# A change to a kernel

A Trainium2 kernel in raw Bass. Each change is traced through the code before it is run; then its result is given, and at the end why.

## The inputs

From the reference program:

~~~python
kernel_name = 'mk_decoder_preln_d1_seqx_r4_7cb0f6'
~~~

The reference program's inputs, by name, type and shape:

~~~text
x: float32 [2, 1024, 256]
ctx_768: float32 [2, 77, 192]
L0_attn_Wq: float32 [256, 256]
L0_attn_bq: float32 [256]
L0_attn_Wk: float32 [256, 256]
L0_attn_bk: float32 [256]
L0_attn_Wv: float32 [256, 256]
L0_attn_bv: float32 [256]
L0_attn_Wo: float32 [256, 256]
L0_attn_bo: float32 [256]
L0_attn_Wrf: float32 [1, 16, 16, 64]
L0_xattn_Wq: float32 [256, 256]
L0_xattn_bq: float32 [256]
L0_xattn_Wk: float32 [192, 256]
L0_xattn_bk: float32 [256]
L0_xattn_Wv: float32 [192, 256]
L0_xattn_bv: float32 [256]
L0_xattn_Wo: float32 [256, 256]
L0_xattn_bo: float32 [256]
L0_ffn_w_q: float32 [256, 512]
L0_ffn_w_k: float32 [256, 512]
L0_ffn_w_gate: float32 [256, 64]
L0_ffn_value_experts: float32 [8, 8, 256, 64]
L0_ffn_output_experts: float32 [8, 8, 64, 256]
~~~

## The kernel

This version passes the check below. Parts that the changes do not touch are left out, as marked.

~~~python
import concourse.bass as bass
from concourse import mybir
from contextlib import ExitStack
def decoder_layer(nc: bass.Bass, d, out: bass.AP):
    fp32 = mybir.dt.float32
    fp32r = mybir.dt.float32r
    bf16 = mybir.dt.bfloat16
    u32 = mybir.dt.uint32
    ALU = mybir.AluOpType
    ACT = mybir.ActivationFunctionType
    AX = mybir.AxisListType
    ACROSS_MAX = bass.bass_isa.ReduceOp.max
    P = 128
    B, S, D = d["x"].shape
    TT = S // P
    CH = 512
    NC = S // CH
    TC = CH // P
    DA = D // P
    HALF = P // 2
    H1, HD1, NF = 16, 16, 64
    V1W = HD1 + 1
    PAIRS1 = H1 // 2
    WIN = 3 * 2 * V1W
    FIRST_SUMS = H1 // 2 + 2
    EPS_LN = 1e-5
    H2, HD2 = 8, 32
    DCP, SKV = d["ctxT"].shape[0], d["ctxT"].shape[2] // B
# ... lines 29 to 37 left out
    PAIRS3 = H3 // 2
    SCALE3 = float(HD3) ** -0.5
    HK = H3 * HD3
    G = H3 * E3
    BLOCKS = [(c, j) for c in range(NC) for j in range(TC * (c + 1))]
    NB = len(BLOCKS)
    NEP = E3 * PAIRS3
    RING = 3
    SLOTS = 2
    MASKS = 4
    FOLD = S // P
    SUMMED = [(0, 0), (0, 1), (0, 2), (1, 0), (1, 1), (1, 2), (0, 3), (1, 3)]
    SUMMED += [(e, p) for e in range(2, E3) for p in range(PAIRS3)]
    STEP_OF = {at: n for n, at in enumerate(SUMMED)}
    GW = G + H3
    ctx = ExitStack()
    with ctx:
        def sb(name, shape, dt=fp32):
            return ctx.enter_context(nc.sbuf_tensor(name, shape, dt))
        X = sb("X", [P, B, TT, D])
# ... lines 58 to 89 left out
        REGION = 15636
        region = sb("region", [P, REGION])
        at = [0]
        def view(words):
            v = region[:, at[0]:at[0] + words]
            at[0] += words
            assert at[0] <= REGION, at
            return v
# ... lines 98 to 130 left out
        PT = view(RING * 2 * CH).rearrange("p (n h s) -> p n h s", n=RING, h=2)
        after = at[0]
# ... lines 133 to 150 left out
        k_hi, k_lo, q_hi, q_lo = ([sb(f"{n}{i}", [P, S], fp32r) for i in range(2)]
                                  for n in ("k_hi", "k_lo", "q_hi", "q_lo"))
        o_lo = lambda p: (wide_hi, wide_lo)[p // 2][:, p % 2, :]
        gb = sb("gb", [P, S])
        hot_T = gb[0:G, :].bitcast(bf16)[:, 0:S]
        gate_T = gb[G:GW, :]
        hot_rows = nc.dram_tensor("hot_rows", (B, G, S), bf16, kind="Internal").ap()
        gate_rows = nc.dram_tensor("gate_rows", (B, H3, S), fp32, kind="Internal").ap()
        den_rows = nc.dram_tensor("den_rows", (B, H3, S), fp32, kind="Internal").ap()
        scale_rows = nc.dram_tensor("scale_rows", (B, H3, S), fp32, kind="Internal").ap()
        halves_kept = nc.dram_tensor("halves_kept", (2 * E3, 2, P, 4 * D), fp32, kind="Internal").ap()
        ps = ctx.enter_context(nc.psum_tensor("ps", [P, 8, CH], fp32))
        ROUNDS = [[(1, 0), (5, 1)], [(4, 0)], [(5, 0)], [(6, 0)], [(4, 1), (6, 1)], [(7, 0)], [(7, 1)],
                  [(0, 0), (2, 0)], [(3, 0)]]
        NR = len(ROUNDS)
        PER = dict(
            var_ready=3 * TT, rstd_ready=3 * TT, shift_ready=3 * TT, ve_ready=3 * TT, xn_ready=3 * TT, xnT_ps=3 * TT, xT_ready=3 * TT, bias_added=2 * TT,
            k_ps=2 * NC, k_sb=2 * NC, q_ps=2 * NC, q_sb=2 * NC, v_ps=TT, v_sb=TT, kk_sb=1, kk_ps=1,
            fk_ps=TT, mk_ready=DA * TT, fk_sub=TT, e_ready=TT, ak_top_ready=1, k_max_ready=1, ak_ready=1, w_ready=1, wv_ready=2, v_ones=2,
            n_ps=2, n_sb=1, nT_ps=1, n_blk=6, za_ps=1, n_ready=3,
            f_ps=2 * TT, top_ready=2 * TT * DA, f_sub=2 * TT, f_exp=2 * TT, fT_ps=2 * TT, fT_sb=2 * TT,
            num_ps=2 * TT, cx_ready=2 * TT, cxT_ps=2 * TT, cxT_sb=2 * TT, y_ps=2 * TT,
            q2_ps=2 * NC, q2_sb=2 * NC,
            gate_ps=NC, gate_exp=NC, g_ready=NC, gT_ps=1, gT_a=1,
            val_ps=TT * E3, val_a=TT, val_v=TT * (E3 - 1), v3_ready=TT + 1,
            qk_ps=PAIRS3 * 2 * NC, qk_hi=PAIRS3 * 2 * NC, qk_lo=PAIRS3 * 2 * NC,
            s_ps=PAIRS3 * NR, s_max=PAIRS3 * NR, tile_max=PAIRS3, mxT_ps=PAIRS3, m_row=PAIRS3 * NC,
            st_ps=PAIRS3 * NB, pt_ready=PAIRS3 * NB, av_used=PAIRS3 * NB, added=PAIRS3 * (NB - NC), added_b=NB - NC,
            den_ps=PAIRS3 * NC, den_sb=PAIRS3 * NC, o_sb=PAIRS3 * NC, dc_ready=PAIRS3,
            oT_ready=PAIRS3 * NC, o_round=PAIRS3 * NC, o_lo_ready=PAIRS3 * NC,
            mo_hi_ready=NEP, mo_lo_ready=NEP,
            x_lo=TT, windows_clear=1, piece_hi=2 * E3, piece_lo=2 * E3, mo_used=NEP, bank_full=TC - 1, out_ready=TC,
        )
        sem = {n: ctx.enter_context(nc.semaphore(n)) for n in PER}
        (const_in, cols_in, rows_in, kv_in, side_in, halves_in, wk_in, shift_made, x_next, front_in, later_in, w3_in, expert_in,
         v2_placed, stored, cleared, blocks_clear, casts, w3_hi, w3_lo, c2k_ps, c2v_ps, c2k_sb, c2v_sb, dve_step) = (
            ctx.enter_context(nc.semaphore(n)) for n in (
                "const_in", "cols_in", "rows_in", "kv_in", "side_in", "halves_in", "wk_in", "shift_made", "x_next", "front_in", "later_in",
                "w3_in", "expert_in", "v2_placed", "stored", "cleared", "blocks_clear", "casts", "w3_hi", "w3_lo",
                "c2k_ps", "c2v_ps", "c2k_sb", "c2v_sb", "dve_step"))
        rows_kept, gates_in, den_kept, den_in, scale_kept, gc_in = (
            ctx.enter_context(nc.semaphore(n)) for n in (
                "rows_kept", "gates_in", "den_kept", "den_in", "scale_kept", "gc_in"))
        x_in = [ctx.enter_context(nc.semaphore(f"x_in{i}")) for i in range(TT // 2)]
        mask_in = [ctx.enter_context(nc.semaphore(f"mask_in{i}")) for i in range(MASKS)]
        piece_kept, piece_in, last_in = ([ctx.enter_context(nc.semaphore(f"{n}{i}")) for i in range(SLOTS)]
                                         for n in ("piece_kept", "piece_in", "last_in"))
        block = ctx.enter_context(nc.Block())
        def until(eng, name, b, k):
            if b * PER[name] + k > 0:
                eng.wait_ge(sem[name], b * PER[name] + k)
        SETUP = 1
        LOADS_KV, LOADS_SIDE, LOADS_HALVES, LOADS_FRONT, LOADS_LATER = 3, 1, 8, 3, 4
        N1_RUNS = [(0, 1, 0), (1, PAIRS1 - 1, 2 * V1W), (PAIRS1 - 1, PAIRS1, 4 * V1W)]
        PIECES = 2 * E3
        V2_RUNS = [(h, max(h * SKV, c * P), min((h + 1) * SKV, (c + 1) * P), c)
                   for c in range(K2C) for h in range(FIRST2[c], FIRST2[c] + HEADS2[c])]
        FIRST_OF = [sum(TC * (k + 1) for k in range(c)) for c in range(NC)]
        ENDS = [sum(TC * (k + 1) for k in range(c + 1)) for c in range(NC)]
        RINGED = [u for u in range(NB) if u not in FIRST_OF]
        ORDER = [*range(E3), *range(E3 + SLOTS, PIECES), *range(E3, E3 + SLOTS)]
        PIECES_AT = {(0, 2): 8, (0, 6): 9, (0, 10): 10, (1, 2): 11, (1, 6): 12, (1, 10): 13, (2, 2): 14, (2, 6): 15}
        PARTS = [(p, c) for p in range(PAIRS3) for c in range(NC)]
        ROUND_AT = {(2, 8): 0, (2, 10): 1, (3, 2): 2, (3, 4): 3}
        SCALED_AFTER, NORMALISED_AFTER = 2, 5
        MASKS_AHEAD = SCALED_AFTER + 1
        MASKED_AT = {5: 0, 6: 1}
        STATS_AT = {3 * t + 6: t for t in range(TT)}
        APPLY_AT = {3 * t + 8: t for t in range(TT)}
        TURN_AT = {3 * t + 9: t for t in range(TT)}
        SQUARES_AT = {1: range(0, 2), 2: range(2, 6), 5: range(6, 10), 6: range(10, 14), 7: range(14, 16)}
        QUERIES_AT = {3: (0,), 4: (1,), 7: (2, 3)}
        OFFSET = (0, 10)
        VALUES_AT = OFFSET[1] + TT + 1
        LAST = VALUES_AT + TT
        GATES_AT, GATE_BANK = (VALUES_AT + 2, VALUES_AT + 5), (6, 5)
        PROJECT = [(1, 0), (0, 0), (1, 1), (0, 1)]
        PROJECT_AT = {16: 0, 18: 1, 20: 2, 22: 3}
        ROUNDS_AT = {26: (0, 1), 32: (2, 3), 38: (4, 5), 44: (6, 7), 50: (8,)}
        MAX_ROW_AT = 53
        SUMS_AT = {4: 1, 8: 0}
        ROUND_AHEAD = {3: 1, 5: 3, 7: 5, 9: 7}
        ROUND_BEHIND = {2: 0, 4: 2, 6: 4, 8: 6, 10: 8}
        COMBINED_AT = 6
        NORMALISED_AT = {(2, 0): 0, (3, 0): 1, (3, 9): 2}
        BY_SCALAR = 5
        max_at = lambda t, c: t if t < TC else t + TC * c
        width_of = lambda t, c: min(CH, (t + 1) * P - c * CH)
        def row_bank(b, a, t):
            return 7 if a else 3 if b else 4 + t % 2
        def round_bank(p, m):
            return 4 if p == 0 and m % 2 else 6
        def sums_bank(p, c):
            return 0 if (p, c) == (PAIRS3 - 1, NC - 1) else 4 + c
        def due(s, lag):
            return [(a, s - OFFSET[a] - lag) for a in range(2) if 0 <= s - OFFSET[a] - lag < TT]
        def piece_used(eng, b, q, p=PAIRS3 - 1):
            if q < E3:
                until(eng, "val_ps", b, (q + 1) * TT)
            else:
                until(eng, "mo_used", b, STEP_OF[q - E3, p] + 1)
        def piece_here(eng, b, q, last):
            if b == 0 and q < E3 + SLOTS:
                until(eng, "piece_lo", 0, ORDER.index(q) + 1)
            else:
                fetched = 32 * ((b * PIECES + q - E3 - SLOTS) // SLOTS + 1)
                eng.wait_ge((last_in if last else piece_in)[q % SLOTS], fetched)
        @block.sync
        def _(sp):
            xv = d["x"].rearrange("b (t p) e -> b p t e", p=P)
            ov = out.rearrange("b (t p) e -> b p t e", p=P)
            for i in range(TT // 2):
                sp.dma_start(X[:, 0, 2 * i:2 * i + 2, :], xv[0, :, 2 * i:2 * i + 2, :]).then_inc(x_in[i], 16)
                if i == 0:
                    sp.dma_start(const[:, :], d["const"]).then_inc(const_in, 16)
            for w, n in ((W2k, "W2k"), (W2v, "W2v"), (ctxT, "ctxT")):
                sp.dma_start(w, d[n]).then_inc(kv_in, 16)
            sp.dma_start(WkT[:, :, :], d["WkT"]).then_inc(wk_in, 16)
            sp.dma_start(cols[:, :], d["cols"]).then_inc(cols_in, 16)
            sp.dma_start(bv2, d["bv2"]).then_inc(side_in, 16)
            for i in range(2):
                part = slice(i * HALF, (i + 1) * HALF)
                for k in range(2):
                    to = slice(k * HALF, (k + 1) * HALF)
                    sp.dma_start(side_f[to, 0, i, :], d["const"][part, 0:P]).then_inc(halves_in, 16)
                    sp.dma_start(side_f[to, 1:3, i, :], d["neg_f"][part]).then_inc(halves_in, 16)
            sp.dma_start(rows[:, :, :], d["rows"]).then_inc(rows_in, 16)
            for w, n in ((W0, "W0"), (WvT, "WvT"), (WqT, "WqT")):
                sp.dma_start(w[:, :, :], d[n]).then_inc(front_in, 16)
            for w, n in ((WoT, "WoT"), (W2q, "W2q"), (W2o, "W2o"), (Wg, "Wg")):
                sp.dma_start(w[:, :, :], d[n]).then_inc(later_in, 16)
            sp.dma_start(expert[:, :], d["W3q"]).then_inc(w3_in, 16)
            sp.dma_start(X[:, 1, :, :], xv[1]).then_inc(x_next, 16)
            sp.wait_ge(blocks_clear, 2)
            sp.wait_ge(c2v_sb, B)
            for h, r0, r1, c in V2_RUNS:
                w0 = (h - FIRST2[c]) * V2W
                sp.dma_start(vblk[r0 - c * P:r1 - c * P, :, c, w0:w0 + V2W],
                             v2[r0 - h * SKV:r1 - h * SKV, :, h, :]).then_inc(v2_placed, 16)
            sp.wait_ge(w3_lo, 1)
            sp.dma_start(expert[:, :], d["W3k"]).then_inc(w3_in, 16)
            sp.wait_ge(w3_lo, 2)
            def keep_rows(b):
                until(sp, "gT_a", b, 1)
                sp.dma_start(hot_rows[b], hot_T).then_inc(rows_kept, 16)
                sp.dma_start(gate_rows[b], gate_T).then_inc(rows_kept, 16)
            def fetch_piece(b, q, last):
                cs = slice((PAIRS3 - 1) * D, PAIRS3 * D) if last else slice(0, (PAIRS3 - 1) * D)
                for half, w in enumerate((expert_hi, expert_lo)):
                    sp.dma_start(w[:, q % SLOTS, cs].bitcast(fp32), halves_kept[q, half, :, cs]
                                 ).then_inc((last_in if last else piece_in)[q % SLOTS], 16)
            def fetch_whole(b, q):
                for last in (False, True):
                    fetch_piece(b, q, last)
            def fetch_mask(b, n):
                e, p = SUMMED[n]
                for i in range(2):
                    row = (2 * p + i) * E3 + e
                    sp.dma_start(masks[i * HALF:(i + 1) * HALF, n % MASKS, :],
                                 hot_rows[b, row:row + 1, :].broadcast_to([HALF, S])
                                 ).then_inc(mask_in[n % MASKS], 16)
            def load_piece(k):
                q = ORDER[k]
                sp.dma_start(expert[:, :], d["value_experts" if q < E3 else "output_experts"][:, q % E3, :]
                             ).then_inc(expert_in, 16)
            def keep_piece(k):
                until(sp, "piece_lo", 0, k + 1)
                if k + 1 < PIECES:
                    load_piece(k + 1)
                for half, w in enumerate((expert_hi, expert_lo)):
                    sp.dma_start(halves_kept[ORDER[k], half], w[:, k % SLOTS, :].bitcast(fp32)
                                 ).then_inc(piece_kept[k % SLOTS], 16)
            def spread_sums(b, p):
                until(sp, "den_sb", b, NC * (p + 1))
                for i in range(2):
                    sp.dma_start(den_rows[b, 2 * p + i:2 * p + i + 1, :], den[i * HALF:i * HALF + 1, :]
                                 ).then_inc(den_kept, 16)
                if p == 0:
                    sp.wait_ge(rows_kept, 32 * (b + 1))
                    sp.dma_start(gc, gate_rows[b].rearrange("h (p e) -> p h e", e=FOLD)).then_inc(gc_in, 16)
                sp.wait_ge(den_kept, 32 * (b * PAIRS3 + p + 1))
                sp.dma_start(dc, den_rows[b, 2 * p:2 * p + 2, :].rearrange("h (p e) -> p h e", e=FOLD)
                             ).then_inc(den_in, 16)
            def spread_scales(b, p):
                until(sp, "dc_ready", b, p + 1)
                sp.dma_start(scale_rows[b, 2 * p:2 * p + 2, :].rearrange("h (p e) -> p h e", e=FOLD), dc
                             ).then_inc(scale_kept, 16)
                until(sp, "oT_ready", b, NC * p)
                sp.wait_ge(scale_kept, 16 * (b * PAIRS3 + p + 1))
                for i in range(2):
                    sp.dma_start(gb[i * HALF:(i + 1) * HALF, :],
                                 scale_rows[b, 2 * p + i:2 * p + i + 1, :].broadcast_to([HALF, S])
                                 ).then_inc(gates_in, 16)
# ... lines 344 to 372 left out
                def next_mask(n):
                    until(sp, "mo_lo_ready", b, n + 1)
                    fetch_mask(b, n + MASKS)
# ... lines 376 to 399 left out
        def _(pool):
            cleared_so_far = [0]
            def clear(what, value):
                pool.memset(what, value).then_inc(cleared, 1)
                cleared_so_far[0] += 1
                pool.wait_ge(cleared, cleared_so_far[0])
            clear(minus_half[:, :], -0.5)
            def piece_low(b, q):
                g = b * PIECES + q
                until(pool, "piece_hi", b, q + 1)
                pool.tensor_tensor(expert_lo[:, g % SLOTS, :], expert[:, :],
                                   expert_hi[:, g % SLOTS, :].bitcast(fp32), ALU.subtract
                                   ).then_inc(sem["piece_lo"], 1)
                until(pool, "piece_lo", b, q + 1)
            for b in range(B):
# ... lines 415 to 428 left out
                def add_bias(b, a, t):
                    until(pool, "xn_ready", b, a * TT + t + 1)
                    if b + a + t == 0:
                        pool.wait_ge(rows_in, 16)
                    pool.tensor_tensor(X[:, b, t, :], X[:, b, t, :], rows[:, 1 + a, :],
                                       ALU.add).then_inc(sem["bias_added"], 1)
                    until(pool, "bias_added", b, a * TT + t + 1)
                def norm_step(b, a, s):
                    if s < TT:
                        rstd_of(b, a, s)
                    if s and a < 2:
                        add_bias(b, a, s - 1)
# ... lines 441 to 457 left out
                if b == 0:
                    for t in range(0, TT, 2):
                        rstd_of_two(t)
                    for t in range(TT):
                        add_bias(b, 0, t)
                until(pool, "oT_ready", b, 0)
                pool.memset(N1w, 0.0).then_inc(sem["windows_clear"], 1)
                until(pool, "windows_clear", b, 1)
# ... lines 466 to 491 left out
                def outputs_low(k):
                    p, c = PARTS[k]
                    cs = slice(c * CH, (c + 1) * CH)
                    until(pool, "o_round", b, k + 1)
                    pool.tensor_tensor(o_lo(p)[:, cs], oT[:, p, cs], o_lo(p)[:, cs].bitcast(fp32),
                                       ALU.subtract).then_inc(sem["o_lo_ready"], 1)
                    until(pool, "o_lo_ready", b, k + 1)
                def add_up(p, u):
                    c, j = BLOCKS[u]
                    lo, k = max(0, j - TC * c) * P, p * len(RINGED) + RINGED.index(u)
                    heads = slice(0, 2 if p < PAIRS3 - 1 else 1)
                    until(pool, "pt_ready", b, p * NB + u + 1)
                    if j == 1:
                        until(pool, "av_used", b, p * NB + FIRST_OF[c] + 1)
                    pool.tensor_tensor(acc(c)[:, heads, lo:CH], acc(c)[:, heads, lo:CH],
                                       PT[:, k % RING, heads, lo:CH], ALU.add).then_inc(sem["added"], 1)
                    until(pool, "added", b, k + 1)
                for p in range(PAIRS3):
                    for u in range(NB):
                        if u in RINGED:
                            add_up(p, u)
                        if b == 0 and (p, u) in PIECES_AT:
                            piece_low(b, PIECES_AT[p, u])
                        if (p, u) in ROUND_AT:
                            outputs_low(ROUND_AT[p, u])
                for k in range(len(ROUND_AT), len(PARTS)):
                    outputs_low(k)
                for n in range(NEP):
# ... lines 520 to 524 left out
        def _(act):
            def copy(dst, src, name):
                act.activation(dst, src, ACT.Copy).then_inc(sem[name], 1)
            def norm_apply(b, a, t):
                i, idx = t % 4, a * TT + t
                until(act, "shift_ready", b, idx + 1)
                if idx >= 2:
                    until(act, "xnT_ps", b, idx - 1)
                act.activation(xn[:, t % 2, :], X[:, b, t, :], ACT.Identity, bias=shift[:, i, 0:1],
                               scale=rstd[:, i, 0:1]).then_inc(sem["xn_ready"], 1)
            def norm_evac(b, a, t):
                until(act, "xnT_ps", b, a * TT + t + 1)
                if a == 2:
                    act.activation(wide_hi[:, :, t * P:(t + 1) * P],
                                   ps[:, 7, 0:D].rearrange("p (a s) -> p a s", a=DA), ACT.Copy)
                copy(xT[:, :, t * P:(t + 1) * P],
                     ps[:, row_bank(b, a, t), 0:D].rearrange("p (a s) -> p a s", a=DA), "xT_ready")
            def biased(dst, n, bank, col, ready, name, b):
                c, half = n // 2, n % 2
                until(act, ready, b, n + 1)
                act.activation(dst[:, half, c * CH:(c + 1) * CH], ps[:, bank + n % 2, :], ACT.Identity,
                               bias=cols[:, col + half:col + half + 1]).then_inc(sem[name], 1)
            def piece_high(b, q):
                g = b * PIECES + q
                act.wait_ge(expert_in, 16 * (g + 1))
                if SLOTS <= q < E3 + SLOTS:
                    piece_used(act, b, q - SLOTS)
                if q >= SLOTS:
                    act.wait_ge(piece_kept[q % SLOTS], 32 * (q // SLOTS))
                copy(expert_hi[:, g % SLOTS, :], expert[:, :], "piece_hi")
# ... lines 555 to 574 left out
            for b in range(B):
# ... lines 576 to 595 left out
                def gates(c):
                    until(act, "gate_ps", b, c + 1)
                    act.activation(g3[:, c * TC:(c + 1) * TC].rearrange("p t h e -> p (t h e)"),
                                   ps[:, GATE_BANK[c], 0:TC * G], ACT.Exp, scale=-1.0).then_inc(sem["gate_exp"], 1)
                def features_exp(a, t):
                    wide, scale = (H1 * NF, 1.0) if a == 0 else (K2, SCALE2)
                    until(act, "f_sub", b, a * TT + t + 1)
                    act.activation(phi[:, t % 2, 0:wide], phi[:, t % 2, 0:wide], ACT.Exp,
                                   scale=scale).then_inc(sem["f_exp"], 1)
# ... lines 605 to 644 left out
                def projected_high(p, n):
                    (which, c), i = PROJECT[n], p % 2
                    until(act, "qk_ps", b, p * 2 * NC + n + 1)
                    if p >= 2:
                        until(act, "st_ps", b, (p - 1) * NB)
                    dst = (q_hi, k_hi)[which][i]
                    act.activation(dst[:, c * CH:(c + 1) * CH], ps[:, 6 + n % 2, :], ACT.Copy,
                                   scale=(SCALE3, 1.0)[which]).then_inc(sem["qk_hi"], 1)
                def rounded(k):
                    p, c = PARTS[k]
                    until(act, "oT_ready", b, k + 1)
                    if k == 0:
                        until(act, "qk_ps", b, PAIRS3 * 2 * NC)
                    copy(o_lo(p)[:, c * CH:(c + 1) * CH], oT[:, p, c * CH:(c + 1) * CH], "o_round")
                def weights(p, u):
                    c, j = BLOCKS[u]
                    lo, g = max(0, j - TC * c) * P, p * NB + u
                    until(act, "st_ps", b, g + 1)
                    if j == 0:
                        dst = acc(c)
                        if p:
                            until(act, "den_ps", b, NC * (p - 1) + c + 1)
                    else:
                        k = p * len(RINGED) + RINGED.index(u)
                        dst = PT[:, k % RING]
                        if k >= RING:
                            p0, r0 = divmod(k - RING, len(RINGED))
                            until(act, "av_used", b, p0 * NB + RINGED[r0] + 1)
                            until(act, "added", b, k - RING + 1)
                            if p0 == PAIRS3 - 1:
                                until(act, "added_b", b, r0 + 1)
                    act.activation(dst[:, :, lo:CH], ps[:, 2 * (g % 2):2 * (g % 2) + 2, 0:CH - lo], ACT.Exp
                                   ).then_inc(sem["pt_ready"], 1)
                def outputs(p, c):
                    until(act, "av_used", b, p * NB + ENDS[c])
                    copy(oT[:, p, c * CH:(c + 1) * CH], ps[:, 4 + c, :], "o_sb")
                def sums(p, c):
                    until(act, "den_ps", b, NC * p + c + 1)
                    if c == 0 and p:
                        act.wait_ge(den_kept, 32 * (b * PAIRS3 + p))
                    copy(den[:, c * CH:(c + 1) * CH], ps[:, sums_bank(p, c), :], "den_sb")
                if b == 0:
                    for q in range(SLOTS, SLOTS + 2):
                        piece_high(b, q)
                for n in range(2 * NC):
                    projected_high(0, n)
                if b == 0:
                    for q in range(SLOTS + 2, E3):
                        piece_high(b, q)
                for p in range(PAIRS3):
                    for u in range(NB):
                        weights(p, u)
                        if u == 0:
                            for n in range(2 * NC if p + 1 < PAIRS3 else 0):
                                if p and n == NC:
                                    outputs(p - 1, 1)
                                projected_high(p + 1, n)
                            if p == PAIRS3 - 1:
                                outputs(p - 1, 1)
                        if u == ENDS[0]:
                            outputs(p, 0)
                        if u in SUMS_AT and (p or SUMS_AT[u] == 0):
                            sums(p - SUMS_AT[u], SUMS_AT[u])
                        if b == 0 and (p, u) in PIECES_AT:
                            piece_high(b, PIECES_AT[p, u])
                        if (p, u) in ROUND_AT:
                            rounded(ROUND_AT[p, u])
                for k in range(len(ROUND_AT), NC * (PAIRS3 - 1)):
                    rounded(k)
                outputs(PAIRS3 - 1, 1)
                sums(PAIRS3 - 1, 1)
                for k in range(NC * (PAIRS3 - 1), len(PARTS)):
                    rounded(k)
                for n in range(NEP):
                    if b + 1 < B and n in APPLY_AT:
                        norm_apply(b + 1, 0, APPLY_AT[n])
                    if b + 1 < B and n in TURN_AT:
                        norm_evac(b + 1, 0, TURN_AT[n])
        @block.vector
        def _(dve):
            steps = [0]
            def step(ins):
                steps[0] += 1
                ins.then_inc(dve_step, 1)
                dve.wait_ge(dve_step, steps[0])
            def norm_stats(b, a, t):
                i, idx = t % 4, a * TT + t
                step(dve.bn_stats(st[:, t % 2, :], X[:, b, t, :]))
                if idx >= 4:
                    until(dve, "shift_ready", b, idx - 3)
                dve.bn_aggr(mv[:, i, :], st[:, t % 2, :]).then_inc(sem["var_ready"], 1)
            dve.memset(kblk[:, :, :, :], 0.0).then_inc(blocks_clear, 1)
            dve.memset(vblk[:, :, :, :], 0.0).then_inc(blocks_clear, 1)
            for t in range(TT):
                if t % 2 == 0:
                    dve.wait_ge(x_in[t // 2], 16)
                norm_stats(0, 0, t)
            for t in range(BY_SCALAR, TT):
                until(dve, "shift_ready", 0, t + 1)
                until(dve, "xn_ready", 0, t)
                until(dve, "xnT_ps", 0, t - 1)
                dve.tensor_scalar(xn[:, t % 2, :], X[:, 0, t, :], mv[:, t % 4, 0:1], rstd[:, t % 4, 0:1],
                                  ALU.subtract, ALU.mult).then_inc(sem["xn_ready"], 1)
            dve.wait_ge(const_in, 16)
            dve.wait_ge(side_in, 16 * LOADS_SIDE)
            step(dve.memset(v2[:, :, :, HD2:V2W], 1.0))
            for bb in range(B):
                dve.wait_ge(c2v_ps, B)
                dve.tensor_tensor(v2[:, bb, :, 0:HD2],
                                  ps[0:SKV, 6, bb * D:(bb + 1) * D].rearrange("p (h k) -> p h k", h=H2),
                                  bv2[0:SKV].rearrange("p (h k) -> p h k", h=H2),
                                  ALU.add).then_inc(c2v_sb, 1)
            dve.wait_ge(halves_in, 16 * LOADS_HALVES)
            dve.tensor_copy(side[:, 0:6, :], side_f.rearrange("p w i s -> p (w i) s")).then_inc(casts, 1)
            dve.memset(ones_b, 1.0).then_inc(casts, 1)
            dve.memset(ones_f, 1.0).then_inc(casts, 1)
            dve.scalar_tensor_tensor(minus_tile[:, :], ident[:, 0:TT], -1.0, ident[:, HALF:HALF + TT],
                                     ALU.mult, ALU.subtract).then_inc(casts, 1)
            for b in range(B):
                dve.memset(V1[:, :, :, HD1:V1W], 1.0).then_inc(sem["v_ones"], 1)
                dve.memset(V1_all[:, TT * H1 * V1W:], 1.0).then_inc(sem["v_ones"], 1)
                def key_weights():
                    until(dve, "kk_ps", b, 1)
                    step(dve.scalar_tensor_tensor(ak_all, ps[:, 6, 0:TT * H1], -0.5, mk_all, ALU.mult, ALU.add))
                    dve.tensor_reduce(ak_top, ak.rearrange("p t h -> p h t"), AX.X, ALU.max
                                      ).then_inc(sem["ak_top_ready"], 1)
                for t in range(TT):
                    f = ps[:, 2 - 2 * (t % 2):4 - 2 * (t % 2), :].rearrange("p g (a h f) -> p a g h f", a=DA, f=NF)
                    m4 = mk[:, t, :].rearrange("p (a g h) -> p a g h", a=DA, g=2)
                    e4 = E1[:, t, :].rearrange("p (a g h f) -> p a g h f", a=DA, g=2, f=NF)
                    until(dve, "fk_ps", b, t + 1)
                    for a in range(DA):
                        dve.tensor_reduce(m4[:, a], f[:, a], AX.X, ALU.max).then_inc(sem["mk_ready"], 1)
# ... lines 778 to 820 left out
                def place_sums():
                    until(dve, "nT_ps", b, 1)
                    until(dve, "windows_clear", b, 1)
                    nT = ps[:, 5, :].rearrange("p (k w) -> p k w", w=HALF)
                    for k0, k1, w0 in N1_RUNS:
                        dve.tensor_copy(N1w[0:HALF, k0:k1, w0:w0 + V1W], nT[0:HALF, k0:k1, 0:V1W]
                                        ).then_inc(sem["n_blk"], 1)
                        dve.tensor_copy(N1w[HALF:P, k0:k1, w0 + V1W:w0 + 2 * V1W], nT[HALF:P, k0:k1, V1W:2 * V1W]
                                        ).then_inc(sem["n_blk"], 1)
                for s in range(LAST):
                    if s - 2 in GATES_AT:
                        gates(GATES_AT.index(s - 2))
                    for a, t in due(s, 0):
                        i = t % 2
                        H = (H1, H2)[a]
                        until(dve, "f_ps", b, a * TT + t + 1)
                        F = (NF, SKV)[a]
# ... lines 838 to 858 left out
                    for a, t in due(s, 2):
                        i = t % 2
                        H, HD, W = (H1, HD1, V1W) if a == 0 else (H2, HD2, V2W)
# ... lines 862 to 880 left out
                def projected_low(p, n):
                    (which, c), i = PROJECT[n], p % 2
                    cs, bank = slice(c * CH, (c + 1) * CH), ps[:, 6 + n % 2, :]
                    until(dve, "qk_hi", b, p * 2 * NC + n + 1)
                    if which:
                        last = dve.tensor_tensor(k_lo[i][:, cs], bank, k_hi[i][:, cs].bitcast(fp32), ALU.subtract)
                    else:
                        last = dve.scalar_tensor_tensor(q_lo[i][:, cs], bank, SCALE3, q_hi[i][:, cs].bitcast(fp32),
                                                        ALU.mult, ALU.subtract)
                    last.then_inc(sem["qk_lo"], 1)
                def maximum(p, m):
                    if m == 0:
                        until(dve, "mxT_ps", b, p)
                    if m + p == 0:
                        until(dve, "v3_ready", b, 1)
                    until(dve, "s_ps", b, p * NR + m + 1)
                    from_col, first = 0, round_bank(p, m)
                    for t, c in ROUNDS[m]:
                        w, at = width_of(t, c), max_at(t, c)
                        last = dve.tensor_reduce(mx[:, :, at:at + 1], ps[:, first:first + 2, from_col:from_col + w], AX.X, ALU.max)
                        from_col += w
                    last.then_inc(sem["s_max"], 1)
                    if m == COMBINED_AT:
                        until(dve, "s_max", b, p * NR + m + 1)
                        dve.tensor_tensor(mx[:, :, TC:TT], mx[:, :, TC:TT], mx[:, :, TT:TT + TC], ALU.max
                                          ).then_inc(sem["tile_max"], 1)
                def max_row(p):
                    until(dve, "mxT_ps", b, p + 1)
                    if b + p == 0:
                        dve.wait_ge(casts, 4)
                    if p >= 2:
                        until(dve, "st_ps", b, (p - 1) * NB)
                    for c in range(NC):
                        ts = slice(c * TC, (c + 1) * TC)
                        dve.tensor_tensor(m_rows[:, p % 2, :].rearrange("p (t s) -> p t s", t=TT)[:, ts],
                                          ps[:, 6, 0:P].unsqueeze(1).broadcast_to([P, TC, P]),
                                          minus_tile[:, ts].unsqueeze(2).broadcast_to([P, TC, P]), ALU.mult
                                          ).then_inc(sem["m_row"], 1)
                def scaled(p):
                    dve.wait_ge(den_in, 16 * (b * PAIRS3 + p + 1))
                    step(dve.reciprocal(dc, dc))
                    dve.wait_ge(gc_in, 16 * (b + 1))
                    dve.tensor_tensor(dc, dc, gc[:, 2 * p:2 * p + 2, :], ALU.mult).then_inc(sem["dc_ready"], 1)
                def normalise(p):
                    dve.wait_ge(gates_in, 32 * (b * PAIRS3 + p + 1))
                    for c in range(NC):
                        cs = slice(c * CH, (c + 1) * CH)
                        until(dve, "o_sb", b, NC * p + c + 1)
                        dve.tensor_tensor(oT[:, p, cs], oT[:, p, cs], gb[:, cs], ALU.mult
                                          ).then_inc(sem["oT_ready"], 1)
                def add_up(u):
                    c, j = BLOCKS[u]
                    p, r = PAIRS3 - 1, RINGED.index(u)
                    lo, k = max(0, j - TC * c) * P, p * len(RINGED) + r
                    until(dve, "pt_ready", b, p * NB + u + 1)
                    if j == 1:
                        until(dve, "av_used", b, p * NB + FIRST_OF[c] + 1)
                    if r:
                        until(dve, "added_b", b, r)
                    dve.tensor_tensor(acc(c)[:, 1, lo:CH], acc(c)[:, 1, lo:CH], PT[:, k % RING, 1, lo:CH], ALU.add
                                      ).then_inc(sem["added_b"], 1)
                def masked_high(n):
                    p, i = SUMMED[n][1], n % 2
                    dve.wait_ge(mask_in[n % MASKS], 32 * ((b * NEP + n) // MASKS + 1))
                    if n < 2:
                        until(dve, "st_ps", b, (PAIRS3 - 1 + n) * NB)
                    else:
                        until(dve, "mo_used", b, n - 1)
                    dve.tensor_tensor(k_hi[i][:, :], oT[:, p, :], masks[:, n % MASKS, :], ALU.mult
                                      ).then_inc(sem["mo_hi_ready"], 1)
                def masked_low(n):
                    p, i = SUMMED[n][1], n % 2
                    until(dve, "o_lo_ready", b, NC * (p + 1))
                    dve.tensor_tensor(q_hi[i][:, :], o_lo(p).bitcast(fp32), masks[:, n % MASKS, :], ALU.mult
                                      ).then_inc(sem["mo_lo_ready"], 1)
                for n in range(TT, TT * E3):
                    e, t = n // TT, n % TT
                    until(dve, "val_ps", b, n + 1)
                    if e == 1:
                        until(dve, "val_a", b, t + 1)
                    chosen = hot[:, t, :, e].bitcast(u32)
                    dve.copy_predicated(V3[:, t].rearrange("p (h k) -> p h k", k=HD3),
                                        chosen.unsqueeze(2).broadcast_to([P, H3, HD3]),
                                        ps[:, n % 4, :].rearrange("p (h k) -> p h k", k=HD3)
                                        ).then_inc(sem["val_v"], 1)
                    if n - 1 in PROJECT_AT:
                        projected_low(0, PROJECT_AT[n - 1])
                    for m in ROUNDS_AT.get(n, ()):
                        maximum(0, m)
                    if n == MAX_ROW_AT:
                        max_row(0)
                for p in range(PAIRS3):
                    for u in range(NB):
                        if p + 1 < PAIRS3:
                            if u == 0:
                                if p:
                                    max_row(p)
                                for n in range(2 * NC):
                                    projected_low(p + 1, n)
                            for at in (ROUND_AHEAD, ROUND_BEHIND):
                                if u in at:
                                    maximum(p + 1, at[u])
                        else:
                            if u == 0:
                                max_row(p)
                            if u in RINGED:
                                add_up(u)
                        if p and u == (4 if p == PAIRS3 - 1 else 5):
                            scaled(p - 1)
                        if p == PAIRS3 - 1 and u in MASKED_AT:
                            (masked_high, masked_low)[MASKED_AT[u]](0)
                        if (p, u) in NORMALISED_AT:
                            normalise(NORMALISED_AT[p, u])
                for n in range(NEP):
                    if n:
                        masked_high(n)
                        masked_low(n)
                    if n == SCALED_AFTER:
                        scaled(PAIRS3 - 1)
                    if n == NORMALISED_AFTER:
                        normalise(PAIRS3 - 1)
                        until(dve, "oT_ready", b, len(PARTS))
                    if b + 1 < B and n in STATS_AT:
                        if n == min(STATS_AT):
                            dve.wait_ge(x_next, 16)
                        norm_stats(b + 1, 0, STATS_AT[n])
                for i in range(TC):
                    if i < TC - 1:
                        until(dve, "bank_full", b, i + 1)
                    else:
                        until(dve, "mo_used", b, NEP)
                    dve.tensor_tensor(X[:, b, 2 * i:2 * i + 2, :],
# ... lines 1013 to 1015 left out
        def _(pe):
            mm = pe.matmul
            def norm_transpose(b, a, t):
                idx = a * TT + t
                until(pe, "xn_ready", b, idx + 1)
                until(pe, "xT_ready", b, idx if b + a else idx - 1)
                for h in range(DA):
                    last = pe.transpose(ps[:, row_bank(b, a, t), h * P:(h + 1) * P],
                                        xn[:, t % 2, h * P:(h + 1) * P], ident)
                last.then_inc(sem["xnT_ps"], 1)
# ... lines 1026 to 1044 left out
            def projection(n, bank, w, name):
                c, half = n // 2, n % 2
                for i in range(DA):
                    last = mm(ps[:, bank + n % 2, :], w[:, i, half * P:(half + 1) * P],
                              xT[:, i, c * CH:(c + 1) * CH], start=(i == 0), stop=(i == DA - 1))
                last.then_inc(sem[name], 1)
            def cross_keys(a):
                for i in range(2):
                    last = mm(ps[:, 7, a * B * SKV:(a + 1) * B * SKV], W2k[:, i, a * P:(a + 1) * P], ctxT[:, i, :],
                              start=(i == 0), stop=(i == 1))
                last.then_inc(c2k_ps, 1)
            def cross_values(bb):
                for i in range(2):
                    last = mm(ps[0:SKV, 6, bb * D:(bb + 1) * D], ctxT[:, i, bb * SKV:(bb + 1) * SKV], W2v[:, i, :],
                              start=(i == 0), stop=(i == 1))
                last.then_inc(c2v_ps, 1)
            pe.wait_ge(const_in, 16)
            def key_projection(b, n):
                until(pe, "xT_ready", b, (n // 2 + 1) * TC)
                if n >= 2:
                    until(pe, "k_sb", b, n - 1)
                projection(n, 0, WkT, "k_ps")
            def key_features(b, t):
                until(pe, "k_sb", b, 2 * NC if t else 2)
                if t >= 2:
                    until(pe, "fk_sub", b, t - 1)
                for a in range(DA):
                    for g in range(2):
                        r, wide = slice(g * HALF, (g + 1) * HALF), CH // 2
                        last = mm(ps[:, 2 - 2 * (t % 2) + g, a * wide:(a + 1) * wide],
                                  kqT[r, a, t * P:(t + 1) * P], W0[r, a, g * wide:(g + 1) * wide],
                                  start=True, stop=True)
                last.then_inc(sem["fk_ps"], 1)
# ... lines 1078 to 1093 left out
            for b in range(B):
# ... lines 1095 to 1125 left out
                def gates(c):
                    until(pe, "xT_ready", b, 2 * TT + (c + 1) * TC)
                    until(pe, "cx_ready", b, 2 * TT)
                    if c:
                        until(pe, "var_ready", b, 3 * TT)
                    for t in range(TC):
                        for i in range(DA):
                            last = mm(ps[:, GATE_BANK[c], t * G:t * G + 96],
                                      xT[:, i, (c * TC + t) * P:(c * TC + t + 1) * P], Wg[:, i, :],
                                      start=(t + i == 0), stop=(t == TC - 1 and i == DA - 1), skip_group_check=True)
                    last.then_inc(sem["gate_ps"], 1)
# ... lines 1137 to 1230 left out
                def project(p, n):
                    which, c = PROJECT[n]
                    if n >= 2:
                        until(pe, "qk_lo", b, p * 2 * NC + n - 1)
                    elif p:
                        until(pe, "m_row", b, NC * p)
                    parts = [(w, x, i) for i in range(DA)
                             for w, x in ((W3_hi, wide_hi), (W3_lo, wide_hi), (W3_hi, wide_lo))]
                    for k, (w, x, i) in enumerate(parts):
                        last = mm(ps[:, 6 + n % 2, :], w[:, which, i, p * P:(p + 1) * P], x[:, i, c * CH:(c + 1) * CH],
                                  start=(k == 0), stop=(k == len(parts) - 1))
                    last.then_inc(sem["qk_ps"], 1)
                def half_of(h):
                    return slice(h * HALF, (h + 1) * HALF)
# ... lines 1245 to 1272 left out
                def max_rows(p):
                    until(pe, "tile_max", b, p + 1)
                    until(pe, "s_max", b, (p + 1) * NR)
                    pe.transpose(ps[:, 6, 0:P], mx_all, ident).then_inc(sem["mxT_ps"], 1)
# ... lines 1277 to 1321 left out
                def sums(p, c):
                    until(pe, "added", b, p * len(RINGED) + ENDS[c] - c - 1)
                    if sums_bank(p, c) == 0:
                        until(pe, "pt_ready", b, PAIRS3 * NB)
                    if p == PAIRS3 - 1:
                        until(pe, "added_b", b, ENDS[c] - c - 1)
                    if sums_bank(p, c) == 4 + c:
                        until(pe, "o_sb", b, NC * p + c + 1)
                    for h in range(2):
                        last = mm(ps[half_of(h), sums_bank(p, c), :], ones_f, acc(c)[:, h, :], start=True, stop=True)
                    last.then_inc(sem["den_ps"], 1)
# ... lines 1333 to 1350 left out
                for p in range(PAIRS3):
# ... lines 1352 to 1360 left out
                    for u in range(1, NB - 1, 2):
# ... lines 1362 to 1364 left out
                        transposed(p, u + 1)
                        early = SUMS_AT.get(u + 1) == 1
                        if early and p:
                            sums(p - 1, 1)
                        if more and u + 1 in ROUND_BEHIND:
                            scores(p + 1, ROUND_BEHIND[u + 1])
                        if u + 1 in SUMS_AT and not early:
                            sums(p, 0)
                        weigh(p, u - 1)
# ... lines 1374 to 1384 left out
                    def high(t):
                        for w in (expert_hi, expert_lo):
                            mm(ps[:, 4 + t // 2, t % 2 * D:(t % 2 + 1) * D], k_hi[n % 2][:, t * P:(t + 1) * P],
                               w[:, slot, columns], start=(n == 0 and t % 2 == 0 and w is expert_hi),
                               stop=False, skip_group_check=True)
                    def low(t):
                        return mm(ps[:, 4 + t // 2, t % 2 * D:(t % 2 + 1) * D], q_hi[n % 2][:, t * P:(t + 1) * P],
                                  expert_hi[:, slot, columns], start=False, stop=(n == NEP - 1),
                                  skip_group_check=True)
# ... lines 1394 to 1413 left out
                    last.then_inc(sem["mo_used"], 1)
                    if b + 1 < B and n in TURN_AT:
                        norm_transpose(b + 1, 0, TURN_AT[n])
def kernel(x, ctx_768, L0_attn_Wq, L0_attn_bq, L0_attn_Wk, L0_attn_bk, L0_attn_Wv, L0_attn_bv, L0_attn_Wo,
# ... lines 1418 to 1423 left out
    P = 128
    arr = lambda a: np.asarray(a)
    def halves(w):
        w = arr(w)
        return w.reshape(w.shape[0] // P, P, -1).transpose(1, 0, 2)
    x, c = arr(x), arr(ctx_768)
    B, S, D = x.shape
    DC = c.shape[2]
# ... lines 1432 to 1438 left out
    E, H, _, K = ve.shape
# ... lines 1440 to 1444 left out
    TT = S // P
    const = np.concatenate([
        np.eye(P), np.where(r // NF == k // NF, 1e-6, 0.0),
        (r // HD1 == np.arange(96)[None, :]), (r % (H * E) == np.arange(H * E)[None, :]),
        np.tile(np.arange(E)[None, :], (P, 1))], axis=1).astype(f)
# ... lines 1450 to 1470 left out
    for name, a in data.items():
        a = np.ascontiguousarray(a)
        arrays[f"in_{name}"] = a
        d[name] = nc.dram_tensor(f"in_{name}", a.shape, mybir.dt.from_np(a.dtype), kind="ExternalInput").ap()
    out = nc.dram_tensor("out_0", (B, S, D), mybir.dt.from_np(x.dtype), kind="ExternalOutput").ap()
# ... lines 1476 to 1479 left out
~~~

## The check

Each version is built for the chip and then run in the instruction-level simulator with its race detector on. The run must end, and the outputs must be finite and agree with the reference within bounds. A version can fail by a data race, a semaphore race, a deadlock, NaN or inf, wrong values, a read of memory that it has not written, or a refusal by the build. The simulator fills memory that was never written with NaN and refuses most reads of bytes that still belong to an earlier tile. The race detector takes semaphore waits and drains, with what follows from them, as order. Queue order serves between TensorE's matmuls and transposes, except in the row-tile case below; on another engine it does not order a compute instruction's write after an earlier compute instruction's read, whatever the distance. It also counts as data races, when nothing orders them, two engines on one PSUM bank and 32-partition quadrant, reads included; two matmuls from different row tiles of one tiling mode into one bank and quadrant; and two Pool instructions in which different Q7 cores both read or both write the same 16 partitions, the cores being counted from each operand's start partition. A wait on an engine's compute instruction covers its earlier compute instructions. Most reads of SBUF or PSUM bytes last written under another tensor's name are refused, padding included.

## Change 1, to the kernel above

~~~diff
--- before.py
+++ after.py
@@ -211,10 +211,10 @@
         ORDER = [*range(E3), *range(E3 + SLOTS, PIECES), *range(E3, E3 + SLOTS)]
         PIECES_AT = {(0, 2): 8, (0, 6): 9, (0, 10): 10, (1, 2): 11, (1, 6): 12, (1, 10): 13, (2, 2): 14, (2, 6): 15}
         PARTS = [(p, c) for p in range(PAIRS3) for c in range(NC)]
-        ROUND_AT = {(2, 8): 0, (2, 10): 1, (3, 2): 2, (3, 4): 3}
+        ROUND_AT = {(2, 4): 0, (2, 5): 1, (3, 2): 2, (3, 4): 3}
         SCALED_AFTER, NORMALISED_AFTER = 2, 5
         MASKS_AHEAD = SCALED_AFTER + 1
-        MASKED_AT = {5: 0, 6: 1}
+        MASKED_AT = {2: 0, 3: 1}
         STATS_AT = {3 * t + 6: t for t in range(TT)}
         APPLY_AT = {3 * t + 8: t for t in range(TT)}
         TURN_AT = {3 * t + 9: t for t in range(TT)}
@@ -228,11 +228,11 @@
         PROJECT_AT = {16: 0, 18: 1, 20: 2, 22: 3}
         ROUNDS_AT = {26: (0, 1), 32: (2, 3), 38: (4, 5), 44: (6, 7), 50: (8,)}
         MAX_ROW_AT = 53
-        SUMS_AT = {4: 1, 8: 0}
+        SUMS_AT = {2: 1, 6: 0}
         ROUND_AHEAD = {3: 1, 5: 3, 7: 5, 9: 7}
         ROUND_BEHIND = {2: 0, 4: 2, 6: 4, 8: 6, 10: 8}
         COMBINED_AT = 6
-        NORMALISED_AT = {(2, 0): 0, (3, 0): 1, (3, 9): 2}
+        NORMALISED_AT = {(2, 0): 0, (3, 0): 1, (3, 11): 2}
         BY_SCALAR = 5
         max_at = lambda t, c: t if t < TC else t + TC * c
         width_of = lambda t, c: min(CH, (t + 1) * P - c * CH)
@@ -709,9 +709,9 @@
                             piece_high(b, PIECES_AT[p, u])
                         if (p, u) in ROUND_AT:
                             rounded(ROUND_AT[p, u])
+                outputs(PAIRS3 - 1, 1)
                 for k in range(len(ROUND_AT), NC * (PAIRS3 - 1)):
                     rounded(k)
-                outputs(PAIRS3 - 1, 1)
                 sums(PAIRS3 - 1, 1)
                 for k in range(NC * (PAIRS3 - 1), len(PARTS)):
                     rounded(k)
@@ -946,6 +946,7 @@
                         until(dve, "st_ps", b, (PAIRS3 - 1 + n) * NB)
                     else:
                         until(dve, "mo_used", b, n - 1)
+                    until(dve, "oT_ready", b, NC * (p + 1))
                     dve.tensor_tensor(k_hi[i][:, :], oT[:, p, :], masks[:, n % MASKS, :], ALU.mult
                                       ).then_inc(sem["mo_hi_ready"], 1)
                 def masked_low(n):
~~~

### Trace

1. The diff, hunk by hunk.
 - `ROUND_AT`: parts 0 and 1 move from (2,8),(2,10) to (2,4),(2,5), on Scalar (`rounded`, o_round) and Pool (`outputs_low`, o_lo_ready). They touch oT and wide_hi.
 - `MASKED_AT`: masked_high(0) and masked_low(0) move to u=2 and u=3 of the last pair. They touch k_hi[0], q_hi[0], masks.
 - `SUMS_AT`: sums(p-1,1) moves to u=2 and sums(p,0) to u=6. They touch banks 5 and 4, acc, den, den_ps, den_sb.
 - `NORMALISED_AT`: normalise(2) moves from (3,9) to (3,11). It touches oT[2], gb.
 - Scalar tail: outputs(3,1) now precedes rounded(4) and rounded(5).
 - `masked_high`: a new wait on oT_ready.

2. Sizes. ROUNDS and the piece indices give TT=8, NC=2, TC=4, PAIRS3=4, E3=8, NB=12, NEP=32. FIRST_OF is [0,4], ENDS is [4,12], and RINGED has ten entries: 1,2,3,5..11.

3. Can Scalar reach rounded(0) at (2,4) and stay there? It waits oT_ready 1 and qk_ps 16. Vector runs normalise(0) at (2,0), after max_row(2) and four projected_low(3,n). Scalar itself passed projected_high(3,0..3) at (2,0), so qk_ps is 16. normalise(0) needs gates_in 32, whose chain is scaled(0) at Vector (1,5), then spread_scales(0). Nothing in it needs Scalar beyond (1,5) by a printed line. Part 1 needs oT_ready 2, from the same normalise.

4. Does rounded(0) overwrite wide_hi under a reader? o_lo(0) is wide_hi[:,0,:], read by TensorE project. `until(act, "qk_ps", b, PAIRS3 * 2 * NC)` follows the last projection, and later parts on Scalar inherit that wait. Pool then waits o_round k+1 before rewriting the bytes.

5. Could Pool blocking at (2,4) withhold piece 15 at (2,6) from the sync queue, and so hold back normalise(0)? That would need keep_piece(15) ahead of spread_scales(0). The sync main sequence is left out and is not guessed at. Piece 14 at (2,2) is unaffected.

6. Sums on TensorE, p=1. At u=1 (u+1=2), sums(0,1) waits added 10 and o_sb 2. Scalar does outputs(0,1) at (1,0), between projected_high(2,1) and (2,2), so it precedes weights(1,1). At u=5 (u+1=6), sums(1,0) waits added 13 and o_sb 3. outputs(1,0) runs at Scalar (1,4), fed by transposed(1,4) in the u=3 iteration. den_ps order stays 0,1,2,3. Bank 5 is written after its output was read, and so is bank 4. Part of `weigh` is left out, but the den_sb counts still come in the same order.

7. Scalar side. sums(0,1) follows weights(1,2), whose transpose is issued before that sum. sums(1,0) at (1,6) waits den_kept 32, from spread_sums(0), which needs den_sb 2, reached at (1,2). It now stands before piece_high(12) at (1,6). A sync order with keep_piece(12) ahead of spread_sums(0) would cycle; that order is left out, and no printed line shows it. acc(1) is overwritten at (p,4) after `until(act, "den_ps", b, NC * (p - 1) + c + 1)`.

8. Last pair. sums(3,0) waits added 33, added_b 3 and o_sb 7. added_b 3 is add_up(3) on Vector at u=3, behind masked_high(0) at u=2 but before masked_low(0). masked_high(0) needs st_ps 36 (pair 2 finished), oT_ready 2 from (2,0), and mask_in. The mask fetch order is left out; a fetch placed behind spread_scales(2) would wait on scaled(2) at u=4, but nothing printed says so.

9. Are k_hi[0] and q_hi[0] free at (3,2) and (3,3)? Pair 2 is their last attention user, and st_ps 36 covers its TensorE reads. The Vector reads in projected_low precede qk_lo, which lies upstream of those matmuls. masked_low(0) also waits o_lo_ready 2, from Pool at (2,4),(2,5).

10. Is masked_high's read of oT ordered after normalise on the same queue? The Trainium skill's Vector page says the drain does not make a same-engine read-after-write safe. The new wait closes it: n=0 needs 2, n=1 needs 4, n=2 needs 6 (normalise(2), now (3,11), before the final loop), n=6 needs 8. The last follows normalise(3) at n=5. None waits on a later Vector instruction.

11. The tail. outputs(3,1) waits av_used 48, not on rounding. rounded(4) and rounded(5) wait oT_ready 5 and 6. normalise(2) at (3,11) follows add_up(11), which needs pt_ready 48, already issued by Scalar. TensorE sums(3,1) needs added_b 10, which precedes normalise(2). No cycle.

12. At (3,2) Scalar runs sums(2,1), then rounded(2), which waits oT_ready 3 from normalise(1) at (3,0). Pool's outputs_low(2) follows. Added 30 was reached before Pool entered pair 3.

13. Weighing: no fault in the printed lines. The riskiest new access is the early masked_high(0), closed by st_ps 36 and the added oT_ready wait. The residual risk is a deadlock through the sync order. A pass is forecast.

Verdict before the run: it passes the check (chance of passing: 72 in 100).

### Result

The version passed the check. It also gave the right result on a Trainium2 chip.

## Why change 1 passed

A near version failed with a data race:

~~~text
RaceCondition: Single-core race (core 0)
READ(region) without proper synchronization with prior op WRITE(region) which is DVE instruction #405, but this READ is only synchronized with DVE instructions through #404.
Prior Instruction I-3576 : DVE TensorTensor wait:S[o_sb]>=5 out=[dt.float32@region_set+6144:[[15636, 128], [1, 512]]] in=[dt.float32@region_set+6144:[[15636, 128], [1, 512]], dt.float32@gb_set:[[1024, 128], [1, 512]]] op=AluOpType.mult  update:S[oT_ready]++1
[cut]
~~~

From that version to this one:

~~~diff
--- before.py
+++ after.py
@@ -947,4 +947,5 @@
                     else:
                         until(dve, "mo_used", b, n - 1)
+                    until(dve, "oT_ready", b, NC * (p + 1))
                     dve.tensor_tensor(k_hi[i][:, :], oT[:, p, :], masks[:, n % MASKS, :], ALU.mult
                                       ).then_inc(sem["mo_hi_ready"], 1)
~~~

The likeliest place to break is `normalise(2)`, moved from `(3, 9)` to `(3, 11)`. Before the move, `add_up(10)` and `add_up(11)` followed it. `add_up(11)` has r = 9 and waits `until(dve, "added_b", b, r)`, met only when `add_up(10)` ends. By the check's rule that a wait on an engine's compute instruction covers its earlier compute instructions, this covered `normalise(2)` in the passing kernel.

At `(3, 11)` the multiply comes after the last `add_up`, so no added_b count includes it. `masked_high(2)` has p = 2 and reads `oT[:, 2, :]`; its `mo_used` 1 concerns n = 0.

The near version shows the gap. DVE #405 waits `S[o_sb]>=5` and raises oT_ready: this is `normalise(2)`, c = 0, b = 0. The read was synchronized only through #404, likely `add_up(11)`. The message cuts off the reader; `masked_high(2)` is likely.

The added `until(dve, "oT_ready", b, NC * (p + 1))` demands 6 there, both halves of that multiply. For n = 6 the count 8 is already awaited after `normalise(3)` at n = 5.

The rule is the race detector's: off TensorE, program order does not make a same-engine read-after-write safe. The message agrees. The simulator pass and the chip result are separate evidence.

The trace in hindsight. Step 10 decided it: n = 2 needs oT_ready 6, from `normalise(2)` at (3,11). It did not say that `add_up(11)` waiting added_b 9 had been one protection of `normalise(2)`, and that Scalar's rounded(4) and rounded(5), then ahead of outputs(3,1), had been another. Step 6 is false in "fed by transposed(1,4)": `outputs(1,0)` waits av_used 1·12 + 4 = 16, so it depends on the weighing of block 3; transposed(1,4) feeds `weights(1,4)`, ahead of it on Scalar. Step 13 is false in calling the early masked_high(0) the riskiest access: the near run's unprotected write is `normalise(2)`, whose likely reader is masked_high(2). Steps 5, 7 and 8 rested on the left-out sync order; the result settles that these doubts caused no deadlock in this version. The other counts hold on recount.

To carry over. When a Vector write is moved past the last instruction whose semaphore a later Vector reader relied on, check which wait now covers that write, since queue order alone does not protect the read.
